# A change to a kernel

A Trainium2 kernel in raw Bass. Each change is traced through the code before it is run; then its result is given, and at the end why.

## The inputs

From the reference program:

~~~python
kernel_name = 'mk_cond_seq_d4_seqx_r4_b946c6'
~~~

The reference program's inputs, by name, type and shape:

~~~text
x: float32 [4, 512, 256]
cond_1024: float32 [4, 256]
L0_cond_norm1_w: float32 [256]
L0_cond_film1_w: float32 [256, 512]
L0_cond_film1_b: float32 [512]
L0_cond_q_w: float32 [256, 256]
L0_cond_q_b: float32 [256]
L0_cond_k_w: float32 [256, 256]
L0_cond_k_b: float32 [256]
L0_cond_v_w: float32 [256, 256]
L0_cond_v_b: float32 [256]
L0_cond_proj_w: float32 [256, 256]
L0_cond_proj_b: float32 [256]
L0_cond_norm2_w: float32 [256]
L0_cond_film2_w: float32 [256, 512]
L0_cond_film2_b: float32 [512]
L0_cond_mlp_w1: float32 [256, 1024]
L0_cond_mlp_b1: float32 [1024]
L0_cond_mlp_w2: float32 [1024, 256]
L0_cond_mlp_b2: float32 [256]
L1_cond_mat_qkv_w: float32 [768, 256]
L1_cond_q_bias: float32 [256]
L1_cond_v_bias: float32 [256]
L1_cond_scale_mul: float32 [1, 16, 1, 1]
L1_cond_proj_w: float32 [256, 256]
L1_cond_proj_b: float32 [256]
L1_cond_ada_w: float32 [1536, 256]
L1_cond_ada_b: float32 [1536]
L1_cond_fc1_w: float32 [1024, 256]
L1_cond_fc1_b: float32 [1024]
L1_cond_fc2_w: float32 [256, 1024]
L1_cond_fc2_b: float32 [256]
L2_cond_Wqkv: float32 [256, 768]
L2_cond_bqkv: float32 [768]
L2_cond_Wproj: float32 [256, 256]
L2_cond_bproj: float32 [256]
L2_cond_W1: float32 [256, 1024]
L2_cond_b1: float32 [1024]
L2_cond_W2: float32 [1024, 256]
L2_cond_b2: float32 [256]
L2_cond_Wt: float32 [256, 1536]
L2_cond_bt: float32 [1536]
L2_cond_g1: float32 [256]
L2_cond_be1: float32 [256]
L2_cond_g2: float32 [256]
L2_cond_be2: float32 [256]
L3_cond_ln_g: float32 [256]
L3_cond_ln_b: float32 [256]
L3_cond_Wg: float32 [256, 256]
L3_cond_bg: float32 [256]
L3_cond_Wb: float32 [256, 256]
L3_cond_bb: float32 [256]
L3_cond_Wqkv: float32 [768, 256]
L3_cond_bqkv: float32 [768]
L3_cond_Wp: float32 [256, 256]
L3_cond_bp: float32 [256]
L3_cond_W1: float32 [1024, 256]
L3_cond_b1: float32 [1024]
L3_cond_W2: float32 [256, 1024]
L3_cond_b2: float32 [256]
~~~

## The kernel

This version passes the check below. Parts that the changes do not touch are left out, as marked.

~~~python
from contextlib import ExitStack
import concourse.bass as bass
from concourse import mybir
F32 = mybir.dt.float32
F32R = mybir.dt.float32r
ALU = mybir.AluOpType
ACT = mybir.ActivationFunctionType
AX_X = mybir.AxisListType.X
LAYERS, BATCH, TOK, DIM, HID = 4, 4, 512, 256, 1024
HEADS, HD = 16, 16
P = 128
CH = DIM // P
TT = TOK // P
MT = HID // P
# ... lines 15 to 20 stand in the diff
EPS = (1e-6, 1e-6, 1e-5, 1e-5)
SCALE = (DIM ** -0.5, 1.0, HD ** -0.5, 1.0)
C_Q, C_K, C_V, C_B1, C_MB, C_G, C_BE, N_COL = 0, 2, 4, 6, 14, 22, 26, 30
R_PB, R_FB, R_GB, R_QK, R_SM, R_LG, R_LB = 0, 1024, 1792, 3328, 3840, 3856, 4112
N_ROW = 4368
def layer(j):
    return j // BATCH
def batch(j):
# ... lines 29 to 143 stand in the diff
    _count[_s[0]] = _count.get(_s[0], 0) + 1
    NTH[_s] = _count[_s[0]]
    if _s[0] in RINGED:
        USE[_s] = len(USES)
        USES.append(_s)
def nth(kind, a, i=0):
    return NTH[(kind, a, i)]
def use(kind, a, i=0):
    return USE[(kind, a, i)] + 1
def cond_blocks_kernel(nc, x, cond, cols, rows, wqkv, wp, w1, w2, wmod, wgate, out):
    x_v = x.rearrange("b (t p) d -> p b t d", p=P)
    out_v = out.rearrange("b (t p) d -> p b t d", p=P)
    with ExitStack() as ctx:
        def sb(name, shape, dt=F32):
            return ctx.enter_context(nc.sbuf_tensor(name, shape, dt))
        def sem(name):
            return ctx.enter_context(nc.semaphore(name))
        X = sb("X", [P, BATCH * TT, DIM])
        ident = sb("ident", [P, P])
        colv = sb("colv", [P, LAYERS, N_COL])
        rowv = sb("rowv", [P, N_ROW])
        condT = sb("condT", [P, CH, BATCH])
        condS = sb("condS", [P, CH, BATCH])
        condE = sb("condE", [P, CH, BATCH])
        condR = sb("condR", [P, CH, BATCH])
        smrow = sb("smrow", [P, HEADS])
        wqkv_s = sb("wqkv_s", [P, CH, 3 * DIM])
        wp_s = sb("wp_s", [P, CH, DIM])
        w1_s = sb("w1_s", [P, CH, HID])
        w2_s = sb("w2_s", [P, MT, DIM])
        wmod_s = sb("wmod_s", [P, CH, 4 * DIM])
        wgate_s = sb("wgate_s", [P, CH, 2 * DIM])
# ... lines 176 to 182 stand in the diff
        postT = sb("postT", [P, CH, TOK])
        qk = sb("qk", [P, 4, TOK])
        sq = sb("sq", [P, TOK])
        qh = sb("qh", [P, 2, TOK], F32R)
        ql = sb("ql", [P, 2, TOK], F32R)
        kh = sb("kh", [P, 2, TOK], F32R)
        kl = sb("kl", [P, 2, TOK], F32R)
        SQ = [sb(f"SQ{i}", [P, 2, TOK], F32R) for i in range(4)]
        SK = [sb(f"SK{i}", [P, 2, TOK], F32R) for i in range(4)]
        VW = HEADS * (HD + 1)
        V = [sb(f"V{i}", [P, TT, VW + 16]) for i in range(2)]
# ... lines 194 to 200 stand in the diff
        mv = sb("mv", [P, 2, TT, 2])
        var = sb("var", [P, 2, TT])
        rstd = sb("rstd", [P, 2, TT])
        mhalf = sb("mhalf", [P, 2 * HEADS])
        ss = sb("ss", [P, TT, 2 * HEADS])
# ... lines 206 to 211 left out
        ST = [ctx.enter_context(nc.psum_tensor(f"ST{i}", [P, 2 * TOK], F32)) for i in range(2)]
        AVB = ctx.enter_context(nc.psum_tensor("AVB", [P, TOK], F32))
        ring = [ctx.enter_context(nc.psum_tensor(f"ring{i}", [P, TOK], F32)) for i in range(RING)]
        def bank(kind, a, i=0):
            return ring[USE[(kind, a, i)] % RING]
        kinds = sorted({s[0] for s in PLAN if not s[0].startswith("load") and s[0] != "stack"})
        done = {k: sem("done_" + k) for k in kinds}
        pe_ring = sem("pe_ring")
        pe_scores = sem("pe_scores")
        pe_av = sem("pe_av")
        pe_s0 = sem("pe_s0")
        unit_out = sem("unit_out")
        hi_ready = sem("hi_ready")
        sq_ready = sem("sq_ready")
        var1, var2 = sem("var1"), sem("var2")
        rstd1, rstd2 = sem("rstd1"), sem("rstd2")
        ss_ready = sem("ss_ready")
# ... lines 229 to 245 stand in the diff
        def STACK_IN(u):
            return 16 * 12 * ((u - UNITS * BATCH) // 4 + 1)
        def SHIFT_IN(u):
            return 16 * 2 * ((u - UNITS * BATCH) // 2 + 1)
        def slot_free(eng, u):
            if u - 4 >= UNITS * BATCH:
                eng.wait_ge(pe_scores, nth("scores", u - 4, 2 * TT - 1))
        def unit_job(u):
            return u // UNITS
        def wcond(l):
            return condS if l in (1, 2) else condT
# ... lines 257 to 283 stand in the diff
                        sp.wait_ge(pe_ring, use("gate", a * BATCH - 1))
                    sp.dma_start(wgate_s[:, :, :], wgate[a - 1].rearrange("(c p) n -> p c n", p=P)).then_inc(in_gate, 16)
                elif kind == "stack":
                    j, g = divmod(a, UNITS)
                    sp.wait_ge(done["k"], nth("k", j, 1))
                    sp.wait_ge(done["q"], nth("q", j, 1))
                    slot_free(sp, a)
                    sp.wait_ge(const_ready, 1)
# ... lines 292 to 305 left out
                elif kind == "final":
                    sp.wait_ge(done["final"], nth("final", a, i))
                    sp.dma_start(out_v[:, batch(a), i], tok2[:, i, :]).then_inc(out_sem, 16)
            sp.wait_ge(out_sem, 16 * BATCH * TT)
        @block.tensor
        def _(pe):
            def claim(kind, a, i):
                n = USE[(kind, a, i)]
                if n >= RING:
                    k, b, m = USES[n - RING]
# ... lines 316 to 337 stand in the diff
                elif kind in ("hT1", "hT2"):
                    src = tok1 if kind == "hT1" else tok2
                    norm = "norm1" if kind == "hT1" else "norm2"
                    pe.wait_ge(done[norm], nth(norm, a))
                    for t in range(TT):
                        mm = pe.transpose(o[:, t * P:(t + 1) * P], src[:, t, i * P:(i + 1) * P], ident[:, :])
                elif kind == "v":
                    for t in range(2):
                        for c in range(CH):
                            tok = (2 * i + t) * P
                            mm = pe.matmul(o[:, t * DIM:(t + 1) * DIM], hT[:, c, tok:tok + P],
                                           wqkv_s[:, c, 2 * DIM:3 * DIM], start=(c == 0), stop=(c == CH - 1))
                elif kind == "qktok":
                    for c in range(CH):
                        mm = pe.matmul(o[:, :], hT[:, c, i * P:(i + 1) * P], wqkv_s[:, c, 0:2 * DIM],
                                       start=(c == 0), stop=(c == CH - 1))
                elif kind in ("q", "k"):
                    off = DIM * (kind == "k") + i * P
                    if layer(a) == 1:
                        pe.wait_ge(done["qknorm"], nth("qknorm", a, TT - 1))
                        for t in range(TT):
                            mm = pe.transpose(o[:, t * P:(t + 1) * P], qk[:, t, off:off + P], ident[:, :])
                    else:
                        for c in range(CH):
                            mm = pe.matmul(o[:, :], wqkv_s[:, c, off:off + P], hT[:, c, :],
                                           start=(c == 0), stop=(c == CH - 1))
                elif kind == "max":
# ... lines 365 to 368 left out
                    mm = pe.matmul(o[:, :], SQ[a % 4][r:r + KS, n // 2, c * P:(c + 1) * P],
                                   SK[a % 4][r:r + KS, n // 2, :], start=True, stop=True)
                elif kind == "shift":
                    pe.wait_ge(done["max"], nth("max", a, 15))
                    mm = pe.transpose(o[0:16, 0:P], m16[:, a % 2, :], ident[:, :])
                elif kind == "scores":
                    n, c, h = nth("scores", a, i) - 1, i // 2, i % 2
                    if i == 0:
                        pe.wait_ge(shifted[a % 2], SHIFT_IN(a))
# ... lines 378 to 384 stand in the diff
                                       SK[a % 4][r:r + KS + 1, h, c * P:(c + 1) * P],
                                       SQ[a % 4][r:r + KS + 1, h, :], start=True, stop=True)
                    mm.then_inc(pe_scores, 1)
                    continue
                elif kind == "av":
# ... lines 390 to 395 left out
                    for n in range(4):
# ... lines 397 to 399 left out
                        mm = pe.matmul(AVB[32 * n:32 * n + 32, :], V[j % 2][:, i, (HD + 1) * h:(HD + 1) * h + 32],
# ... lines 401 to 404 left out
                elif kind == "scores0":
# ... lines 406 to 409 left out
                    if t >= 2:
                        pe.wait_ge(exp0, t - 1)
                    for c in range(CH):
                        mm = pe.matmul(ST[t % 2][:, 0:TOK], qk[:, c, i * P:(i + 1) * P], qk[:, 2 + c, :],
                                       start=(c == 0), stop=(c == CH - 1))
# ... lines 415 to 421 stand in the diff
                    pe.wait_ge(done["pT0"], nth("pT0", a, TT - 1))
                    pe.wait_ge(done["v"], nth("v", a, 1))
                    for t in range(TT):
                        mm = pe.matmul(o[:, :], V[a % 2][:, t, i * P:(i + 1) * P], gT[:, t, :],
                                       start=(t == 0), stop=(t == TT - 1))
                elif kind == "oT1":
                    pe.wait_ge(unit_out, UNITS * (a + 1 - BATCH))
                    for g in range(UNITS):
                        mm = pe.transpose(o[:, g * P:(g + 1) * P], oU[:, g, i * P:(i + 1) * P], ident[:, :])
                elif kind == "oT2":
                    pe.wait_ge(done["oT1"], nth("oT1", a, TT - 1))
                    for t in range(TT):
                        mm = pe.transpose(o[:, t * P:(t + 1) * P], tok2[:, t, i * P:(i + 1) * P], ident[:, :])
                elif kind == "proj":
# ... lines 436 to 440 left out
                    for t in range(2):
                        tok = (2 * i + t) * P
                        for c in range(CH):
                            src = postT[:, c, tok:tok + P] if multi(a) else oU[:, 2 + c, tok:tok + P]
                            mm = pe.matmul(o[:, t * DIM:(t + 1) * DIM], src, wp_s[:, c, :],
                                           start=(c == 0), stop=(c == CH - 1))
                elif kind == "fc1":
                    pe.wait_ge(done["hT2"], nth("hT2", a, CH - 1))
                    for c in range(CH):
                        mm = pe.matmul(o[:, :], w1_s[:, c, i * P:(i + 1) * P], postT[:, c, :],
# ... lines 451 to 471 stand in the diff
                    n = 2 * second + i
                    if not second and a > 0 and i == 0:
                        act.wait_ge(pe_ring, use("v", a - 1, 1))
                    if second and i == 0:
                        act.wait_ge(pe_ring, use("proj", a, 1))
                        if a > 0:
                            act.wait_ge(pe_ring, use("fc1", a - 1, MT - 1))
# ... lines 479 to 482 left out
                elif kind == "v":
# ... lines 484 to 490 left out
                    if multi(a):
                        if layer(a) == 1 and batch(a) < 2 and i == 0:
                            act.wait_ge(done["vones"], batch(a) + 1)
                        for t in range(2):
                            dst = V[a % 2][:, 2 * i + t, 0:VW].rearrange("p (h e) -> p h e", e=HD + 1)[:, :, 0:HD]
                            ins = act.activation(dst, src[:, t * DIM:(t + 1) * DIM].rearrange("p (h d) -> p h d", d=HD),
                                                 ACT.Copy)
                        ins.then_inc(done["v"], 1)
# ... lines 499 to 505 stand in the diff
                        act.wait_ge(ss_ready, t)
                    act.activation(sq[:, :], qk[:, i, :], ACT.Square).then_inc(sq_ready, 1)
                elif kind in ("q", "k"):
                    l = layer(a)
# ... lines 510 to 526 left out
                elif kind == "scores":
# ... lines 528 to 531 left out
                    elif n == 0:
                        act.wait_ge(pe_ring, use("pT0", BATCH - 1, TT - 1))
                    act.activation(probs[:, n % 4, :], ST[n % 2][:, :], ACT.Exp,
                                   scale=SCALE[layer(unit_job(a))]).then_inc(done["scores"], 1)
                elif kind == "scores0":
                    t = nth("scores0", a, i) - 1
# ... lines 538 to 549 stand in the diff
                                   bank(kind, a, i)[:, :].rearrange("p (k q) -> p k q", k=TT),
                                   ACT.Copy).then_inc(done[kind], 1)
                elif kind == "av0":
                    act.wait_ge(pe_ring, use(kind, a, i))
                    if a > 0:
                        act.wait_ge(pe_ring, use("proj", a - 1, 1))
                    act.activation(oU[:, 2 + i, :], bank(kind, a, i)[:, :], ACT.Identity,
                                   bias=colv[:, 0, C_V + i:C_V + i + 1]).then_inc(done[kind], 1)
# ... lines 558 to 565 left out
                elif kind == "oT2":
                    l = layer(a)
                    act.wait_ge(pe_ring, use(kind, a, i))
                    if i == 0 and layer(a - 1) < LAYERS - 1:
                        act.wait_ge(pe_ring, use("fc1", a - 1, MT - 1))
                    elif i == 0:
                        act.wait_ge(pe_ring, use("proj", a - 1, 1))
                    act.activation(postT[:, i, :], bank(kind, a, i)[:, :], ACT.Identity,
                                   bias=colv[:, l, C_V + i:C_V + i + 1],
                                   scale=(1.0 if l < LAYERS - 1 else DIM ** -0.5)).then_inc(done[kind], 1)
                elif kind == "fc1":
# ... lines 577 to 583 stand in the diff
                                   bias=colv[:, layer(a), C_B1 + i:C_B1 + i + 1]).then_inc(done[kind], 1)
        @block.vector
        def _(dve):
            n_seq = [0]
            def link(ins):
                n_seq[0] += 1
                ins.then_inc(dve_seq, 1)
                dve.wait_ge(dve_seq, n_seq[0])
            for i in range(4):
                nc.vector.memset(SK[i][:, :, :].bitcast(F32), 1.0)
            link(nc.vector.memset(mhalf[:, :], -0.5))
# ... lines 595 to 606 stand in the diff
                    if l >= 2:
                        dve.wait_ge(done["hT2"], nth("hT2", (l - 1) * BATCH - 1, CH - 1))
                    mb = colv[:, l, C_MB:C_MB + n].unsqueeze(2).to_broadcast([P, n, BATCH])
                    link(nc.vector.tensor_tensor(modr[:, 0:n, :], bank(kind, a)[:, 0:n * BATCH].rearrange(
                        "p (m b) -> p m b", b=BATCH), mb, ALU.add))
                    for s in range(n // 4):
# ... lines 613 to 619 left out
                        ins = nc.vector.tensor_tensor(modb[:, q, 2 * s:2 * s + 2, :], sc, sh, ALU.add)
                    ins.then_inc(done["mod"], 1)
                elif kind == "vones":
                    dve.wait_ge(pe_ring, use("av0", a - 2, 1))
                    nc.vector.memset(V[a % 2][:, :, :], 1.0).then_inc(done[kind], 1)
# ... lines 625 to 633 stand in the diff
                    w = int(kind == "stat2")
                    l, b = layer(a), batch(a)
                    if w:
                        dve.wait_ge(done["proj"], nth("proj", a, 1))
# ... lines 638 to 644 stand in the diff
                    for t in range(TT):
                        ins = nc.vector.bn_aggr(mv[:, w, t, :], stats[:, w, t, :])
                    if l == 0:
                        link(ins)
                        link(nc.vector.tensor_tensor(var[:, w, :], mv[:, w, :, 0], mv[:, w, :, 0], ALU.mult))
                        ins = nc.vector.tensor_tensor(var[:, w, :], var[:, w, :], mv[:, w, :, 1], ALU.add)
# ... lines 651 to 671 left out
                elif kind == "qktok":
                    dve.wait_ge(pe_ring, use(kind, a, i))
                    if a == BATCH:
                        dve.wait_ge(pe_s0, nth("scores0", BATCH - 1, TT - 1))
                    else:
# ... lines 677 to 682 stand in the diff
                        dve.wait_ge(done["qkss"], nth("qkss", a - 1, TT - 1))
                    nc.vector.tensor_reduce(ss[:, i, :], sq[:, :].rearrange("p (h d) -> p h d", d=HD),
                                            AX_X, ALU.add).then_inc(ss_ready, 1)
                elif kind == "qknorm":
                    dve.wait_ge(done["qkss"], nth("qkss", a, i))
                    r = rs[:, i, :].unsqueeze(2).to_broadcast([P, 2 * HEADS, HD])
                    v = qk[:, i, :].rearrange("p (h d) -> p h d", d=HD)
                    nc.vector.tensor_tensor(v, v, r, ALU.mult).then_inc(done[kind], 1)
# ... lines 691 to 712 left out
                elif kind == "shift":
# ... lines 714 to 716 left out
                    nc.vector.tensor_copy(cT[:, a % 2, :], bank(kind, a)[0:16, 0:P]).then_inc(done["shift"], 1)
                elif kind == "scores0":
                    t = nth(kind, a, i) - 1
                    dve.wait_ge(pe_s0, t + 1)
                    if t >= TT:
                        dve.wait_ge(exp0, t + 1 - TT)
# ... lines 723 to 732 stand in the diff
                        dve.wait_ge(pe_ring, use("hT2", a - 1, CH - 1))
                    elif i == 0:
                        dve.wait_ge(out_sem, 16 * nth("final", a - 1, TT - 1))
                    b = bank(kind, a, i)[:, :].rearrange("p (h e) -> p h e", e=32)
                    link(nc.vector.reciprocal(rcp[:, i % 2, :], b[:, :, HD]))
                    nc.vector.tensor_tensor(tok2[:, i, :].rearrange("p (h d) -> p h d", d=HD), b[:, :, 0:HD],
                                            rcp[:, i % 2, :].unsqueeze(2).to_broadcast([P, HEADS, HD]), ALU.mult
                                            ).then_inc(done[kind], 1)
                elif kind in ("proj", "fc2"):
# ... lines 742 to 756 stand in the diff
            def link(ins):
                n_seq[0] += 1
                ins.then_inc(pool_seq, 1)
                pool.wait_ge(pool_seq, n_seq[0])
# ... lines 761 to 764 left out
            for kind, a, i in PLAN:
                if kind in ("stat1", "stat2"):
# ... lines 767 to 769 left out
                    if a > 0:
                        pool.wait_ge(done["norm2" if w else "norm1"], nth("norm2" if w else "norm1", a - 1))
                    link(nc.gpsimd.tensor_scalar(rstd[:, w, :], src, EPS[l], None, ALU.add))
                    nc.gpsimd.tensor_tensor(rstd[:, w, :], rstd[:, w, :], mhalf[:, 0:TT], ALU.pow
# ... lines 774 to 780 stand in the diff
                    link(nc.gpsimd.tensor_tensor(rs[:, i, :], ss[:, i, :], mhalf[:, :], ALU.pow))
                    nc.gpsimd.tensor_tensor(rs[:, i, 0:HEADS], rs[:, i, 0:HEADS], smrow[:, :], ALU.mult
# ... lines 783 to 813 stand in the diff
    import numpy as np
    import concourse.bacc as bacc
    from concourse.bass_utils import run_bass_kernel_spmd
# ... lines 817 to 820 left out
    def parts(w, order):
# ... lines 822 to 852 left out
    cols = np.stack([np.concatenate([bqkv[l], b1[l], modbias[l], *ga[l]]).reshape(N_COL, P).T
                     for l in range(LAYERS)], axis=1)
    rows = np.concatenate([
# ... lines 856 to 863 left out
    for name, a in host.items():
        a = np.ascontiguousarray(a)
        arrays[f"in_{name}"] = a
        args.append(nc.dram_tensor(f"in_{name}", a.shape, mybir.dt.from_np(a.dtype), kind="ExternalInput").ap())
# ... lines 868 to 871 left out
~~~

## The check

Each version is built for the chip and then run in the instruction-level simulator with its race detector on. The run must end, and the outputs must be finite and agree with the reference within bounds. A version can fail by a data race, a semaphore race, a deadlock, NaN or inf, wrong values, a read of memory that it has not written, or a refusal by the build. The simulator fills memory that was never written with NaN and refuses most reads of bytes that still belong to an earlier tile.

## Change 1, to the kernel above

~~~diff
--- before.py
+++ after.py
@@ -15,6 +15,7 @@
 UNITS = HEADS // 4
 JOBS = LAYERS * BATCH
 TICKS = UNITS * TT
+LEAD = 6
 RING = 3
 BLK = 64
 KS = 3 * HD
@@ -29,115 +30,158 @@
     return j % BATCH
 def multi(j):
     return layer(j) > 0
+def prep(j):
+    at = {t: [] for t in range(TICKS)}
+    if j >= JOBS:
+        return at
+    at[0] += [("stat1", j, 0)]
+    at[1] += [("norm1", j, 0)]
+    at[2] += [("hT1", j, c) for c in range(CH)]
+    if layer(j) == 1:
+        at[3] += [("qktok", j, 0), ("qktok", j, 1)]
+        at[4] += [("qkss", j, 0), ("qktok", j, 2), ("qkss", j, 1), ("qktok", j, 3)]
+        at[5] += [("v", j, 0), ("qkss", j, 2)]
+        at[6] += [("v", j, 1), ("qkss", j, 3)]
+        at[7] += [("qknorm", j, t) for t in range(TT)]
+        at[8] += [(x, j, i) for i in range(2) for x in "qk"]
+        at[8] += [("stack", UNITS * j, 0)]
+    else:
+        at[3] += [("q", j, 0), ("k", j, 0)]
+        at[4] += [("q", j, 1)]
+        at[5] += [("k", j, 1)]
+        at[6] += [("v", j, 0)]
+        at[7] += [("v", j, 1)]
+        at[6] += [("stack", UNITS * j, 0)]
+    at[9] += [("stack", UNITS * j + 1, 0)]
+    at[12] += [("stack", UNITS * j + 2, 0)]
+    return at
+def post(j):
+    at = {t: [] for t in range(TICKS)}
+    if multi(j):
+        at[1] += [("oT1", j, c) for c in range(TT)]
+        at[2] += [("oT2", j, c) for c in range(CH)]
+    at[3] += [("proj", j, 0)]
+    at[4] += [("proj", j, 1)]
+    at[5] += [("stat2", j, 0)]
+    at[6] += [("norm2", j, 0)]
+    if layer(j) < LAYERS - 1:
+        at[8] += [("hT2", j, c) for c in range(CH)]
+        for m, t in enumerate((8, 9, 9, 10, 10, 11, 11, 12)):
+            at[t] += [("fc1", j, m)]
+        for t in range(TT):
+            at[12 + t] += [("fc2", j, t)]
+    else:
+        for t in range(TT):
+            at[7 + t] += [("final", j, t)]
+    return at
+def spread(main, rest):
+    out, n = [], 0
+    for i, step in enumerate(main):
+        out.append(step)
+        upto = len(rest) * (i + 1) // len(main)
+        out += rest[n:upto]
+        n = upto
+    return out + rest[n:]
+def single_window(w):
+    j, n = w - 1, w + 1
+    steps = [("scores0", w, 0), ("scores0", w, 1)]
+    hT = [("hT1", n, c) for c in range(CH)]
+    proj = [("proj", j, 0), ("proj", j, 1)] if j >= 0 else []
+    steps += proj[:1] + [("soft0", w, 0), ("scores0", w, 2)] + proj[1:] + [("soft0", w, 1), ("scores0", w, 3)]
+    steps += hT[:1] + [("soft0", w, 2)] + hT[1:] + [("soft0", w, 3)]
+    if j >= 0:
+        steps += [("stat2", j, 0)]
+    pT = [("pT0", w, t) for t in range(TT)]
+    if layer(n) == 0:
+        steps += spread(pT, [("q", n, 0), ("k", n, 0), ("q", n, 1), ("k", n, 1)])
+        if j >= 0:
+            steps += [("norm2", j, 0)]
+        steps += [("v", n, 0), ("v", n, 1)]
+    else:
+        steps += spread(pT, [("qktok", n, 0), ("qktok", n, 1), ("qkss", n, 0), ("qktok", n, 2)])
+        steps += [("vones", n, 0), ("norm2", j, 0), ("qkss", n, 1), ("qktok", n, 3), ("qkss", n, 2)]
+        steps += [("v", n, 0), ("qkss", n, 3), ("v", n, 1)]
+    steps += [("av0", w, 0), ("av0", w, 1)]
+    fc1, fc2, stat = [], [], []
+    if j >= 0:
+        steps += [("hT2", j, c) for c in range(CH)]
+        fc1 = [("fc1", j, m) for m in range(MT)]
+        fc2 = [("fc2", j, t) for t in range(TT)]
+    if n + 1 < BATCH + 1:
+        stat = [("stat1", n + 1, 0), ("norm1", n + 1, 0)]
+    if layer(n) == 0:
+        steps += fc1[:4] + stat[:1] + fc1[4:] + stat[1:] + fc2
+        return steps
+    u = UNITS * n
+    steps += fc1[:2] + [("qknorm", n, t) for t in range(TT)] + fc1[2:4]
+    steps += [(x, n, i) for i in range(2) for x in "qk"] + [("stack", u, 0), ("stack", u + 1, 0), ("stack", u + 2, 0)]
+    steps += fc1[4:]
+    steps += spread(fc2, [("max", u, i) for i in range(16)])
+    steps += [("shift", u, 0)] + [("max", u + 1, i) for i in range(8)]
+    return steps
+def multi_window(w):
+    before, after = post(w - 1), prep(w + 1)
+    plan, last = [], layer(w) == LAYERS - 1
+    for t in range(TICKS):
+        g, c = divmod(t, TT)
+        rest = before[t] + after[t]
+        if t == 0:
+            rest = [("stack", UNITS * w + 3, 0)] + rest
+        if t == 3 and w == BATCH:
+            rest = [("vones", w + 1, 0)] + rest
+        if t == 11:
+            rest += [("gate", w, 0)]
+        if batch(w) == 2 and not last:
+            if t == 13:
+                rest += [("modrow", layer(w) + 1, i) for i in range(mod_rows(layer(w) + 1))]
+            if t == 14:
+                rest += [("mod", layer(w) + 1, 0)]
+        v = t + LEAD
+        u = UNITS * w + v // TT
+        maxima = [("max", u, 4 * (v % TT) + n) for n in range(4)] if u < UNITS * JOBS else []
+        if v % TT == 0 and UNITS * w + v // TT - 1 < UNITS * JOBS:
+            rest = [("shift", u - 1, 0)] + rest
+        s = [("scores", UNITS * w + g, 2 * c + h) for h in range(2)]
+        if t > 0:
+            av = [("av", UNITS * w + (t - 1) // TT, (t - 1) % TT)]
+        else:
+            av = [("av", UNITS * w - 1, TT - 1)] if w > BATCH else []
+        if maxima:
+            main = [s[0], maxima[0]] + av + [maxima[1], s[1], maxima[2], maxima[3]]
+        else:
+            main = s[:1] + av + s[1:]
+        plan += spread(main, rest)
+        if t == 7 and batch(w) == 2 and not last:
+            plan.append(("load_qkv", layer(w) + 1, 0))
+        if t == 15 and batch(w) == 0:
+            plan.append(("load_post", layer(w), 0))
+        if t == 15 and batch(w) == 2 and layer(w) < LAYERS - 2:
+            plan.append(("load_mod", layer(w) + 2, 0))
+        if t == 15 and batch(w) == 3 and not last:
+            plan.append(("load_gate", layer(w) + 1, 0))
+    return plan
+def mod_rows(l):
+    return 2 if l < LAYERS - 1 else 1
 def plan_steps():
-    plan = []
-    def add(kind, a, i=0):
-        plan.append((kind, a, i))
-    def prep(j):
-        at = {t: [] for t in range(TICKS)}
-        if j >= JOBS:
-            return at
-        at[0] += [("stat1", j, 0)]
-        at[1] += [("norm1", j, 0)]
-        at[2] += [("hT1", j, c) for c in range(CH)]
-        if layer(j) == 1:
-            at[3] += [("qktok", j, t) for t in range(TT)] + [("qkss", j, t) for t in range(TT)]
-            at[4] += [("qknorm", j, t) for t in range(TT)]
-            at[5] += [(x, j, i) for i in range(2) for x in "qk"]
-        else:
-            at[3] += [("q", j, 0), ("k", j, 0)]
-            at[4] += [("q", j, 1), ("k", j, 1)]
-        at[6] += [("v", j, i) for i in range(2)]
-        if multi(j):
-            at[5] += [("stack", UNITS * j, 0)]
-            at[8] += [("stack", UNITS * j + 1, 0)]
-            at[12] += [("stack", UNITS * j + 2, 0)]
-        return at
-    def post(j):
-        at = {t: [] for t in range(TICKS)}
-        if j < 0:
-            return at
-        if multi(j):
-            at[1] += [("oT1", j, c) for c in range(TT)]
-            at[2] += [("oT2", j, c) for c in range(CH)]
-        at[5] += [("proj", j, i) for i in range(2)]
-        at[6] += [("stat2", j, 0)]
-        at[7] += [("norm2", j, 0)]
-        if layer(j) < LAYERS - 1:
-            at[8] += [("hT2", j, c) for c in range(CH)]
-            at[9] += [("fc1", j, m) for m in range(MT // 2)]
-            at[10] += [("fc1", j, m) for m in range(MT // 2, MT)]
-            at[12] += [("fc2", j, 0)]
-            at[13] += [("fc2", j, 1)]
-        else:
-            at[8] += [("final", j, t) for t in range(TT)]
-        return at
-    def weave(attention, maxima, rest):
-        if not attention or not maxima:
-            plan.extend(attention + maxima + rest)
-            return
-        cut = len(rest) // 2
-        scores, av = attention[:2], attention[2:]
-        parts = [scores[:1], maxima[:1], scores[1:], maxima[1:2], rest[:cut], maxima[2:3], av,
-                 rest[cut:], maxima[3:]]
-        for part in parts:
-            plan.extend(part)
-    add("load_mod", 0)
-    add("load_qkv", 0)
-    add("load_post", 0)
-    add("mod", 0)
-    add("load_mod", 1)
-    first = prep(0)
-    for t in range(TICKS):
-        plan.extend(first[t])
-    for w in range(JOBS + 1):
-        before, after = post(w - 1), prep(w + 1)
-        for t in range(TICKS):
-            rest = before[t] + after[t]
-            attention, maxima = [], []
-            g, c = divmod(t, TT)
-            if w < JOBS and multi(w):
-                if t == 0:
-                    add("stack", UNITS * w + 3)
-                attention += [("scores", UNITS * w + g, 2 * c + h) for h in range(2)]
-            if t > 0 and w < JOBS and multi(w):
-                attention += [("av", UNITS * w + (t - 1) // TT, (t - 1) % TT)]
-            if t == 0 and w > BATCH:
-                attention += [("av", UNITS * w - 1, TT - 1)]
-            u = UNITS * w + g + 2
-            if UNITS * BATCH <= u < UNITS * JOBS:
-                maxima = [("max", u, 4 * c + n) for n in range(4)]
-            if c == 0 and UNITS * BATCH <= u - 1 < UNITS * JOBS:
-                rest = [("shift", u - 1, 0)] + rest
-            if w < BATCH:
-                if t < TT:
-                    rest = [("scores0", w, t)] + rest
-                if 2 <= t < 2 + TT:
-                    rest = [("pT0", w, t - 2)] + rest
-                if t in (7, 8):
-                    rest = [("av0", w, t - 7)] + rest
-            if t == 3 and w in (BATCH - 1, BATCH):
-                rest = [("vones", w + 1, 0)] + rest
-            if w < JOBS:
-                last = layer(w) == LAYERS - 1
-                if t == 11 and multi(w):
-                    rest += [("gate", w, 0)]
-                if t == 14 and batch(w) == 2 and not last:
-                    rest += [("mod", layer(w) + 1, 0)]
-            weave(attention, maxima, rest)
-            if w < JOBS:
-                if t == 7 and batch(w) == 2 and not last:
-                    add("load_qkv", layer(w) + 1)
-                if t == 14 and batch(w) == 0 and multi(w):
-                    add("load_post", layer(w))
-                if t == 15 and batch(w) == 2 and layer(w) < LAYERS - 2:
-                    add("load_mod", layer(w) + 2)
-                if t == 15 and batch(w) == 3 and not last:
-                    add("load_gate", layer(w) + 1)
+    plan = [("load_mod", 0, 0), ("load_qkv", 0, 0), ("load_post", 0, 0), ("stat1", 0, 0), ("norm1", 0, 0),
+            ("modrow", 0, 0), ("modrow", 0, 1), ("mod", 0, 0), ("load_mod", 1, 0), ("load_gate", 1, 0)]
+    plan += [s for t in range(2, TICKS) for s in prep(0)[t] if s[0] != "stack"]
+    plan += [("stat1", 1, 0), ("norm1", 1, 0)]
+    for w in range(BATCH):
+        plan += single_window(w)
+        if w == 0:
+            plan.append(("headscale", 1, 0))
+        if w == 2:
+            plan += [("load_qkv", 1, 0), ("modrow", 1, 0), ("modrow", 1, 1), ("mod", 1, 0), ("load_mod", 2, 0)]
+    for w in range(BATCH, JOBS):
+        plan += multi_window(w)
+    plan.append(("av", UNITS * JOBS - 1, TT - 1))
+    for steps in post(JOBS - 1).values():
+        plan += steps
     return plan
 PLAN = plan_steps()
 RINGED = ("hT1", "v", "qktok", "q", "k", "max", "shift", "oT1", "oT2", "proj", "hT2", "fc1",
-          "fc2", "gate", "mod", "pT0", "av0")
+          "fc2", "gate", "modrow", "mod", "pT0", "av0")
 NTH, USE, USES = {}, {}, []
 _count = {}
 for _s in PLAN:
@@ -176,7 +220,8 @@
         modr = sb("modr", [P, 8, BATCH])
         mods = sb("mods", [P, 2, 4, BATCH])
         modb = sb("modb", [P, 2, 4, BATCH])
-        gates = sb("gates", [P, BATCH, 2 * DIM])
+        mrow = sb("mrow", [BATCH, 4 * DIM])
+        gates = sb("gates", [P, 2, 2 * DIM])
         tok1 = sb("tok1", [P, TT, DIM])
         tok2 = sb("tok2", [P, TT, DIM])
         hT = sb("hT", [P, CH, TOK])
@@ -194,7 +239,7 @@
         probs = sb("probs", [P, 4, 2 * TOK])
         oU = sb("oU", [P, UNITS, TOK])
         gT = sb("gT", [P, MT, TOK])
-        tmp = sb("tmp", [P, 2, 2, DIM])
+        tmp = sb("tmp", [P, TT, DIM])
         m16 = sb("m16", [P, 2, 16])
         cT = sb("cT", [16, 2, P], F32R)
         stats = sb("stats", [P, 2, TT, 6])
@@ -229,17 +274,17 @@
         nb_ready = sem("nb_ready")
         exp0 = sem("exp0")
         y1, y2 = sem("y1"), sem("y2")
-        gate_ready = sem("gate_ready")
         stacked = [sem(f"stacked{i}") for i in range(4)]
         shifted = [sem(f"shifted{i}") for i in range(2)]
         x_in = [sem(f"x_in{b}") for b in range(BATCH)]
-        small_in = sem("small_in")
+        cond_in, cols_in, rows_in = sem("cond_in"), sem("cols_in"), sem("rows_in")
         in_qkv, in_post, in_mod, in_gate = sem("in_qkv"), sem("in_post"), sem("in_mod"), sem("in_gate")
         out_sem = sem("out_sem")
         dve_seq, act_seq, pool_seq = sem("dve_seq"), sem("act_seq"), sem("pool_seq")
         const_ready = sem("const_ready")
         cond_ready = sem("cond_ready")
         e_ready = sem("e_ready")
+        clip_ready = sem("clip_ready")
         def post_loads(l):
             return 3 if l < LAYERS - 1 else 1
         POST_IN = [16 * sum(post_loads(i) for i in range(l + 1)) for l in range(LAYERS)]
@@ -257,27 +302,29 @@
         block = ctx.enter_context(nc.Block())
         @block.sync
         def _(sp):
-            sp.dma_start(colv[:, :, :], cols).then_inc(small_in, 16)
-            sp.dma_start(condT[:, :, :], cond.rearrange("(c p) b -> p c b", p=P)).then_inc(small_in, 16)
-            sp.dma_start(rowv[:, :], rows.partition_broadcast(P)).then_inc(small_in, 16)
-            for b in range(BATCH):
-                sp.dma_start(X[:, b * TT:(b + 1) * TT, :], x_v[:, b]).then_inc(x_in[b], 16)
+            sp.dma_start(condT[:, :, :], cond.rearrange("(c p) b -> p c b", p=P)).then_inc(cond_in, 16)
+            sp.dma_start(colv[:, :, :], cols).then_inc(cols_in, 16)
+            sp.dma_start(X[:, 0:TT, :], x_v[:, 0]).then_inc(x_in[0], 16)
             for kind, a, i in PLAN:
                 if kind == "load_qkv":
                     if a > 0:
                         j = (a - 1) * BATCH + 3
                         sp.wait_ge(pe_ring, use("v", j, 1))
                     sp.dma_start(wqkv_s[:, :, :], wqkv[a].rearrange("(c p) n -> p c n", p=P)).then_inc(in_qkv, 16)
+                    if a == 0:
+                        sp.dma_start(rowv[:, :], rows.partition_broadcast(P)).then_inc(rows_in, 16)
+                        for b in range(1, BATCH):
+                            sp.dma_start(X[:, b * TT:(b + 1) * TT, :], x_v[:, b]).then_inc(x_in[b], 16)
                 elif kind == "load_post":
                     if a > 0:
-                        sp.wait_ge(pe_ring, use("fc2", a * BATCH - 1, 1))
+                        sp.wait_ge(pe_ring, use("fc2", a * BATCH - 1, TT - 1))
                     sp.dma_start(wp_s[:, :, :], wp[a].rearrange("(c p) n -> p c n", p=P)).then_inc(in_post, 16)
                     if a < LAYERS - 1:
                         sp.dma_start(w1_s[:, :, :], w1[a].rearrange("(c p) n -> p c n", p=P)).then_inc(in_post, 16)
                         sp.dma_start(w2_s[:, :, :], w2[a].rearrange("(m p) n -> p m n", p=P)).then_inc(in_post, 16)
                 elif kind == "load_mod":
                     if a > 0:
-                        sp.wait_ge(pe_ring, use("mod", a - 1))
+                        sp.wait_ge(pe_ring, use("modrow", a - 1, mod_rows(a - 1) - 1))
                     sp.dma_start(wmod_s[:, :, :], wmod[a].rearrange("(c p) n -> p c n", p=P)).then_inc(in_mod, 16)
                 elif kind == "load_gate":
                     if a > 1:
@@ -316,22 +363,26 @@
                     pe.wait_ge({"proj": y1, "fc2": y2}.get(k, done[k]), nth(k, b, m))
                 return ring[n % RING]
             pe.wait_ge(const_ready, 1)
-            pe.wait_ge(small_in, 48)
             for kind, a, i in PLAN:
                 o = claim(kind, a, i) if kind in RINGED else None
                 mm = None
                 if kind in ("q", "k", "qktok", "v"):
                     pe.wait_ge(done["hT1"], nth("hT1", a, CH - 1))
                     pe.wait_ge(in_qkv, 16 * (layer(a) + 1))
-                if kind == "mod":
+                if kind == "modrow":
                     pe.wait_ge(in_mod, 16 * (a + 1))
                     pe.wait_ge(cond_ready, 1)
-                    for m in range(8 if a < LAYERS - 1 else 4):
-                        for c in range(CH):
-                            mm = pe.matmul(o[:, BATCH * m:BATCH * m + BATCH], wmod_s[:, c, m * P:(m + 1) * P],
-                                           wcond(a)[:, c, :], start=(c == 0), stop=(c == CH - 1))
+                    for c in range(CH):
+                        mm = pe.matmul(o[0:BATCH, :], wcond(a)[:, c, :], wmod_s[:, c, i * TOK:(i + 1) * TOK],
+                                       start=(c == 0), stop=(c == CH - 1))
+                elif kind == "mod":
+                    pe.wait_ge(done["modrow"], nth("modrow", a, mod_rows(a) - 1))
+                    for m in range(4 * mod_rows(a)):
+                        mm = pe.transpose(o[:, BATCH * m:BATCH * (m + 1)], mrow[:, m * P:(m + 1) * P],
+                                          ident[0:BATCH, 0:BATCH])
                 elif kind == "gate":
                     pe.wait_ge(in_gate, 16 * layer(a))
+                    pe.wait_ge(cond_ready, 1)
                     for c in range(CH):
                         mm = pe.matmul(o[:, :], wcond(layer(a))[:, c, batch(a):batch(a) + 1].to_broadcast([P, P]),
                                        wgate_s[:, c, :], start=(c == 0), stop=(c == CH - 1))
@@ -378,7 +429,7 @@
                     if n >= 2:
                         pe.wait_ge(done["scores"], n - 1)
                     else:
-                        pe.wait_ge(done["scores0"], nth("scores0", BATCH - 1, TT - 1))
+                        pe.wait_ge(exp0, BATCH * TT)
                     for par in range(2):
                         r = BLK * par
                         mm = pe.matmul(ST[h][:, par * TOK:(par + 1) * TOK],
@@ -415,7 +466,7 @@
                     mm.then_inc(pe_s0, 1)
                     continue
                 elif kind == "pT0":
-                    pe.wait_ge(done["scores0"], nth("scores0", a, i))
+                    pe.wait_ge(done["soft0"], nth("soft0", a, i))
                     for t in range(TT):
                         mm = pe.transpose(o[:, t * P:(t + 1) * P], probs[:, i, t * P:(t + 1) * P], ident[:, :])
                 elif kind == "av0":
@@ -451,21 +502,27 @@
                                        start=(c == 0), stop=(c == CH - 1))
                 elif kind == "fc2":
                     pe.wait_ge(done["fc1"], nth("fc1", a, MT - 1))
-                    for t in range(2):
-                        tok = (2 * i + t) * P
-                        for m in range(MT):
-                            mm = pe.matmul(o[:, t * DIM:(t + 1) * DIM], gT[:, m, tok:tok + P], w2_s[:, m, :],
-                                           start=(m == 0), stop=(m == MT - 1))
+                    for m in range(MT):
+                        mm = pe.matmul(o[:, 0:DIM], gT[:, m, i * P:(i + 1) * P], w2_s[:, m, :],
+                                       start=(m == 0), stop=(m == MT - 1))
                 if mm is not None:
                     mm.then_inc(pe_ring, 1)
         @block.scalar
         def _(act):
-            act.wait_ge(small_in, 48)
+            act.wait_ge(cond_in, 16)
             act.activation(condE[:, :, :], condT[:, :, :], ACT.Exp, scale=-1.0).then_inc(e_ready, 1)
-            act.wait_ge(cond_ready, 1)
-            act.activation(smrow[:, :], smrow[:, :], ACT.Exp).then_inc(e_ready, 1)
+            act.wait_ge(cols_in, 16)
             for kind, a, i in PLAN:
-                if kind in ("hT1", "hT2"):
+                if kind == "headscale":
+                    act.wait_ge(clip_ready, 1)
+                    act.activation(smrow[:, :], smrow[:, :], ACT.Exp).then_inc(done[kind], 1)
+                elif kind == "modrow":
+                    act.wait_ge(pe_ring, use(kind, a, i))
+                    if a > 0:
+                        act.wait_ge(pe_ring, use("mod", a - 1))
+                    act.activation(mrow[:, i * TOK:(i + 1) * TOK], bank(kind, a, i)[0:BATCH, :], ACT.Copy
+                                   ).then_inc(done[kind], 1)
+                elif kind in ("hT1", "hT2"):
                     l, b, second = layer(a), batch(a), kind == "hT2"
                     act.wait_ge(pe_ring, use(kind, a, i))
                     act.wait_ge(done["mod"], nth("mod", l))
@@ -499,7 +556,7 @@
                     else:
                         act.activation(V[a % 2][:, 2 * i:2 * i + 2, 0:DIM],
                                        src[:, :].rearrange("p (t d) -> p t d", t=2), ACT.Copy).then_inc(done["v"], 1)
-                elif kind == "qktok":
+                elif kind == "qkss":
                     t = nth(kind, a, i) - 1
                     act.wait_ge(done["qktok"], t + 1)
                     if t >= 1:
@@ -538,12 +595,13 @@
                     act.wait_ge(nb_ready, t + 1)
                     if t >= TT:
                         act.wait_ge(pe_ring, use("pT0", a - 1, i))
+                        act.wait_ge(done["soft0"], nth("soft0", a - 1, i))
                     act.activation(probs[:, i, 0:TOK], ST[t % 2][:, 0:TOK], ACT.Exp, bias=nb0[:, i:i + 1],
                                    scale=SCALE[0], accum_out=sum0[:, i:i + 1]).then_inc(exp0, 1)
                 elif kind == "pT0":
                     act.wait_ge(pe_ring, use(kind, a, i))
                     if a > 1:
-                        act.wait_ge(pe_ring, use("fc2", a - 2, 1))
+                        act.wait_ge(pe_ring, use("fc2", a - 2, TT - 1))
                     if a > 0:
                         act.wait_ge(pe_ring, use("av0", a - 1, 1))
                     act.activation(gT[:, 0:TT, i * P:(i + 1) * P],
@@ -577,7 +635,7 @@
                     act.wait_ge(pe_ring, use(kind, a, i))
                     if i == 0:
                         if a > 0:
-                            act.wait_ge(pe_ring, use("fc2", a - 1, 1))
+                            act.wait_ge(pe_ring, use("fc2", a - 1, TT - 1))
                         if a + 1 < BATCH:
                             act.wait_ge(pe_ring, use("av0", a + 1, 1))
                     act.activation(gT[:, i, :], bank(kind, a, i)[:, :], ACT.Gelu,
@@ -595,12 +653,16 @@
             dve.wait_ge(e_ready, 1)
             link(nc.vector.tensor_scalar(condR[:, :, :], condE[:, :, :], 1.0, None, ALU.add))
             link(nc.vector.reciprocal(condE[:, :, :], condR[:, :, :]))
-            nc.vector.tensor_tensor(condS[:, :, :], condT[:, :, :], condE[:, :, :], ALU.mult)
-            nc.vector.tensor_scalar(smrow[:, :], rowv[:, R_SM:R_SM + HEADS], LOG100, None, ALU.min)
-            nc.vector.tensor_scalar(colv[:, LAYERS - 1, C_V:C_V + 2], colv[:, LAYERS - 1, C_V:C_V + 2],
-                                    DIM ** -0.5, None, ALU.mult).then_inc(cond_ready, 1)
+            nc.vector.tensor_tensor(condS[:, :, :], condT[:, :, :], condE[:, :, :], ALU.mult).then_inc(cond_ready, 1)
+            dve.wait_ge(cols_in, 16)
             for kind, a, i in PLAN:
-                if kind == "mod":
+                if kind == "headscale":
+                    nc.vector.tensor_scalar(colv[:, LAYERS - 1, C_V:C_V + 2], colv[:, LAYERS - 1, C_V:C_V + 2],
+                                            DIM ** -0.5, None, ALU.mult)
+                    dve.wait_ge(rows_in, 16)
+                    nc.vector.tensor_scalar(smrow[:, :], rowv[:, R_SM:R_SM + HEADS], LOG100, None, ALU.min
+                                            ).then_inc(clip_ready, 1)
+                elif kind == "mod":
                     l, q = a, a % 2
                     n = 8 if l < LAYERS - 1 else 4
                     dve.wait_ge(pe_ring, use(kind, a))
@@ -625,9 +687,11 @@
                 elif kind == "gate":
                     l, b = layer(a), batch(a)
                     dve.wait_ge(pe_ring, use(kind, a))
-                    if l >= 2:
-                        dve.wait_ge(done["fc2"], nth("fc2", a - BATCH, 1))
-                    nc.vector.tensor_tensor(gates[:, b, :], bank(kind, a)[:, :],
+                    if a - 2 >= BATCH and layer(a - 2) < LAYERS - 1:
+                        dve.wait_ge(done["fc2"], nth("fc2", a - 2, TT - 1))
+                    elif a - 2 >= BATCH:
+                        dve.wait_ge(done["final"], nth("final", a - 2, TT - 1))
+                    nc.vector.tensor_tensor(gates[:, a % 2, :], bank(kind, a)[:, :],
                                             rowv[:, R_GB + 512 * (l - 1):R_GB + 512 * l], ALU.add
                                             ).then_inc(done["gate"], 1)
                 elif kind in ("stat1", "stat2"):
@@ -638,7 +702,7 @@
                     elif l == 0:
                         dve.wait_ge(x_in[b], 16)
                     else:
-                        dve.wait_ge(done["fc2"], nth("fc2", a - BATCH, 1))
+                        dve.wait_ge(done["fc2"], nth("fc2", a - BATCH, TT - 1))
                     for t in range(TT):
                         ins = nc.vector.bn_stats(stats[:, w, t, :], X[:, TT * b + t, :])
                     link(ins)
@@ -677,6 +741,7 @@
                         dve.wait_ge(pe_ring, use("k", a - 1, 1))
                     nc.vector.tensor_tensor(qk[:, i, :], bank(kind, a, i)[:, :], rowv[:, R_QK:R_QK + TOK],
                                             ALU.add).then_inc(done[kind], 1)
+                elif kind == "qkss":
                     t = nth(kind, a, i) - 1
                     dve.wait_ge(sq_ready, t + 1)
                     if a > BATCH and i == 0:
@@ -723,10 +788,11 @@
                     link(nc.vector.tensor_reduce(nm0[:, i:i + 1], ST[t % 2][:, 0:TOK], AX_X, ALU.max, negate=True))
                     nc.vector.tensor_scalar(nb0[:, i:i + 1], nm0[:, i:i + 1], SCALE[0], None, ALU.mult
                                             ).then_inc(nb_ready, 1)
-                    dve.wait_ge(exp0, t + 1)
+                elif kind == "soft0":
+                    dve.wait_ge(exp0, nth(kind, a, i))
                     link(nc.vector.reciprocal(rc0[:, i:i + 1], sum0[:, i:i + 1]))
                     nc.vector.tensor_scalar(probs[:, i, 0:TOK], probs[:, i, 0:TOK], rc0[:, i:i + 1], None,
-                                            ALU.mult).then_inc(done["scores0"], 1)
+                                            ALU.mult).then_inc(done["soft0"], 1)
                 elif kind == "oT1":
                     dve.wait_ge(pe_ring, use(kind, a, i))
                     if i == 0 and layer(a - 1) < LAYERS - 1:
@@ -742,15 +808,20 @@
                     l = layer(a)
                     dve.wait_ge(pe_ring, use(kind, a, i))
                     if kind == "fc2":
-                        dve.wait_ge(done["proj"], nth("proj", a, i))
+                        dve.wait_ge(done["proj"], nth("proj", a, i // 2))
                     elif a > 0 and layer(a - 1) < LAYERS - 1:
-                        dve.wait_ge(done["fc2"], nth("fc2", a - 1, i))
+                        dve.wait_ge(done["fc2"], nth("fc2", a - 1, 2 * i + 1))
                     elif a > 0:
                         dve.wait_ge(done["proj"], nth("proj", a - 1, i))
                     off = (R_PB if kind == "proj" else R_FB) + DIM * l
-                    nc.vector.tensor_tensor(tmp[:, i, :, :], bank(kind, a, i)[:, :].rearrange("p (t d) -> p t d", t=2),
-                                            rowv[:, off:off + DIM].unsqueeze(1).to_broadcast([P, 2, DIM]), ALU.add
-                                            ).then_inc(y1 if kind == "proj" else y2, 1)
+                    if kind == "proj":
+                        nc.vector.tensor_tensor(tmp[:, 2 * i:2 * i + 2, :],
+                                                bank(kind, a, i)[:, :].rearrange("p (t d) -> p t d", t=2),
+                                                rowv[:, off:off + DIM].unsqueeze(1).to_broadcast([P, 2, DIM]), ALU.add
+                                                ).then_inc(y1, 1)
+                    else:
+                        nc.vector.tensor_tensor(tmp[:, i, :], bank(kind, a, i)[:, 0:DIM], rowv[:, off:off + DIM],
+                                                ALU.add).then_inc(y2, 1)
         @block.gpsimd
         def _(pool):
             n_seq = [0]
@@ -774,7 +845,7 @@
                                             ).then_inc(rstd2 if w else rstd1, 1)
                 elif kind == "qkss":
                     pool.wait_ge(ss_ready, nth(kind, a, i))
-                    pool.wait_ge(e_ready, 2)
+                    pool.wait_ge(done["headscale"], 1)
                     if a > BATCH:
                         pool.wait_ge(done["qknorm"], nth("qknorm", a - 1, i))
                     link(nc.gpsimd.tensor_scalar(ss[:, i, :], ss[:, i, :], 1e-24, None, ALU.max))
@@ -783,31 +854,32 @@
                                             ).then_inc(done[kind], 1)
                 elif kind in ("proj", "fc2"):
                     l, b = layer(a), batch(a)
+                    n, t = (2, 2 * i) if kind == "proj" else (1, i)
                     pool.wait_ge(y1 if kind == "proj" else y2, nth(kind, a, i))
+                    y = tmp[:, t:t + n, :]
                     if l in (1, 2):
                         pool.wait_ge(done["gate"], nth("gate", a))
                         off = 0 if kind == "proj" else DIM
-                        g = gates[:, b, off:off + DIM].unsqueeze(1).to_broadcast([P, 2, DIM])
-                        link(nc.gpsimd.tensor_tensor(tmp[:, i, :, :], tmp[:, i, :, :], g, ALU.mult))
-                    xs = X[:, TT * b + 2 * i:TT * b + 2 * i + 2, :]
+                        g = gates[:, a % 2, off:off + DIM].unsqueeze(1).to_broadcast([P, n, DIM])
+                        link(nc.gpsimd.tensor_tensor(y, y, g, ALU.mult))
+                    xs = X[:, TT * b + t:TT * b + t + n, :]
                     if kind == "proj":
                         pool.wait_ge(done["norm1"], nth("norm1", a))
                     else:
                         pool.wait_ge(done["norm2"], nth("norm2", a))
-                    nc.gpsimd.tensor_tensor(xs, xs, tmp[:, i, :, :], ALU.add).then_inc(done[kind], 1)
+                    nc.gpsimd.tensor_tensor(xs, xs, y, ALU.add).then_inc(done[kind], 1)
                     if l == LAYERS - 1 and i == 0:
                         pool.wait_ge(done["gate"], nth("gate", a))
-                        gm, bt = gates[:, b, 0:DIM], gates[:, b, DIM:2 * DIM]
-                        if True:
-                            link(nc.gpsimd.tensor_tensor(sq[:, 0:DIM], gm, rowv[:, R_LB:R_LB + DIM], ALU.mult))
-                            nc.gpsimd.tensor_tensor(gm, gm, rowv[:, R_LG:R_LG + DIM], ALU.mult)
-                            link(nc.gpsimd.tensor_tensor(bt, bt, sq[:, 0:DIM], ALU.add))
+                        gm, bt = gates[:, a % 2, 0:DIM], gates[:, a % 2, DIM:2 * DIM]
+                        link(nc.gpsimd.tensor_tensor(sq[:, 0:DIM], gm, rowv[:, R_LB:R_LB + DIM], ALU.mult))
+                        nc.gpsimd.tensor_tensor(gm, gm, rowv[:, R_LG:R_LG + DIM], ALU.mult)
+                        link(nc.gpsimd.tensor_tensor(bt, bt, sq[:, 0:DIM], ALU.add))
                 elif kind == "final":
                     l, b = layer(a), batch(a)
                     pool.wait_ge(done["norm2"], nth("norm2", a))
                     t = tok2[:, i, :]
-                    link(nc.gpsimd.tensor_tensor(t, t, gates[:, b, 0:DIM], ALU.mult))
-                    link(nc.gpsimd.tensor_tensor(t, t, gates[:, b, DIM:2 * DIM], ALU.add))
+                    link(nc.gpsimd.tensor_tensor(t, t, gates[:, a % 2, 0:DIM], ALU.mult))
+                    link(nc.gpsimd.tensor_tensor(t, t, gates[:, a % 2, DIM:2 * DIM], ALU.add))
                     nc.gpsimd.tensor_tensor(t, t, X[:, TT * b + i, :], ALU.add).then_inc(done["final"], 1)
 LOG100 = 4.605170185988092
 def kernel(**inputs):
~~~

### Trace

1. Hunks in order.
 - LEAD = 6. The plan is rewritten as `prep`, `post`, `spread`, `single_window` and `multi_window`. `modrow` joins RINGED.
 - Buffers: `mrow` [4,1024] is new, `gates` goes from 4 slots to 2, and `tmp` becomes [P,4,256].
 - Semaphores: `small_in` splits into `cond_in`, `cols_in`, `rows_in`. `clip_ready` is new and `gate_ready` goes. `done` gains headscale, modrow and soft0.
 - SP: loads are reordered, with new waits on `modrow` and `fc2 ... TT - 1`.
 - PE: the `small_in` wait goes. modrow/mod run through `mrow`, gate waits `cond_ready`, scores wait `exp0`, pT0 waits soft0, and fc2 has four steps.
 - ACT: headscale, modrow, the squares under `qkss`, and scores0 with a soft0 wait.
 - DVE: headscale, gates slot `a % 2`, the qkss/qktok split, soft0, and per-tile fc2.
 - Pool: `y` slices and the two-slot gates.

2. Does every reader that lost `small_in` still wait? ACT waits `cond_in` 16, writes condE, and increments e_ready. DVE waits e_ready 1, reads condT, and writes condS with cond_ready. PE reads condT or condS only in modrow and gate, both after `pe.wait_ge(cond_ready, 1)`. ACT and DVE wait `cols_in` before the plan. Closed for cond and cols.

3. rowv: DVE reads it in headscale, and after that in proj, fc2, qktok and gate. Window 0 has j = -1, so it has no proj, and n = 1 is layer 0, so it has no qktok. headscale follows window 0 and DVE waits `rows_in` there, before proj(0) in window 1. Pool reads rowv only after done gate, which comes from DVE. Closed.

4. headscale chain: DVE clips smrow and increments clip_ready. ACT waits 1, takes Exp and increments done headscale, and Pool waits that before reading smrow. The colv write for layer 3 precedes the clip on the DVE queue, which the Trainium skill calls strict FIFO. ACT passes clip_ready long before job 12 uses that column.

5. modrow: output `o[0:BATCH, :]` is 4 x 512 fp32, one bank. Stationary is [128,4], moving is [128,512]. ACT copies to mrow in SBUF, and for a > 0 first waits the PE count of mod a-1. mod waits done modrow of `mod_rows(a) - 1`: two rows give 8 transposes, layer 3 gives one row and 4 transposes over mrow columns 0..511. DVE reads n*4 columns with n = 8 or 4, so the counts agree. Each transpose takes [4,128] with `ident[0:4,0:4]` into [128,4], which is legal.

6. wmod_s reload: load_mod 1 waits modrow (0,1), load_mod 2 waits (1,1), and load_mod 3 in window 6 at t=15 waits (2,1), planned at t=13. in_mod reaches 16, 32, 48, 64 one load at a time. mods slot a%2: mod 3 in window 10 waits hT2(7), which ran in window 8.

7. Other loads.
 - load_qkv 1 after window 2 waits v(3,1), planned in window 2. load_qkv 2 comes after t=7 of window 6; v(7,1) is at t=6.
 - load_post 1 after t=15 of window 4 waits fc2(3,3), planned at t=15.
 - load_gate 2 waits gate 7, at t=11 of window 7.
 All look backward in the plan, so SP cannot block on a future step.

8. Single windows: does removing the DVE wait after nb0 break softmax? Plan: s0, s1, soft 0, s2, soft 1, s3, soft 2, soft 3. PE for t=2 waits exp0 1, freeing ST[0]; the DVE max read precedes nb_ready and so the exp. ACT for t>=4 waits both pT0(a-1,i) on PE and done soft0(a-1,i), covering probs and sum0. nb0 is guarded by DVE's `exp0, t + 1 - TT`. The first multi scores wait exp0 16, which is 4*4 increments, so both ST tensors are free. ACT's n == 0 exp waits pT0(3,3).

9. gT and oU in window w: pT0(w) writes gT after fc2(w-2,3) and av0(w-1,1). fc1(w-1) waits av0(w,1) and fc2(w-2,3). fc1(3) waits fc2(2,3), which PE issues after av0(3,1). av0(w) writes oU after proj(w-1,1), earlier in the same window. Closed.

10. qkss: one sq buffer. ACT qkss t waits done qktok t+1 and ss_ready t, DVE waits sq_ready t+1, and Pool waits ss_ready. In window 3 the ring order is p0,k0,p1,k1,p2,p3,k2,k3,v0,v1; p2 claims k0's bank, p3 claims p1's and k3 claims p2's. DVE's qkss0 needs ACT past p2, whose bank needs only k0, already passed by DVE. No cycle.

11. LEAD: window 3 ends with 16 + 8 maxima, six ticks. Window 4 t=0 has v=6, u=17, tiles 8..11, so none is missing or doubled. Shift 17 comes at t=2 and scores 17 at t=4. In window 15 maxima end at t=9 and shift 63 falls at t=10 (v=16); at t=14 the name would be 64, excluded. Stack 4j is at t=6 or 8 of window j-1, its maxima at t=10; stack 4j+3 at t=0 of window j, its maxima at t=6. slot_free at t=9 and t=12 asks for scores ending at t=7 and t=11.

12. Can `shifted[a % 2]` be met by two shifts? Shift u+2 is six ticks after the start of scores u, on a PE that has already passed its wait for shift u. Closed.

13. tmp: fc2 i waits proj i//2, the Pool reader of slice i. Next proj i waits fc2(a-1, 2i+1), covering slices 2i and 2i+1. y2 counts four per job and Pool and claim use nth, so they agree. X: stat1(a) waits fc2(a-4,3); stat1(4) sits in window 2, fc2(0) in window 1.

14. gates, two slots: is gate a written over live data? Gate 6 waits fc2(4,3), finished in window 5. Gate 13 waits fc2(11,3), in window 12. Gate 14 waits final(12,3), in window 13. Pool's increment follows its last gate read. Gates 4 and 5 have no earlier user. Closed.

15. vones(4) is in window 3 before v(4), and vones(5) at t=3 of window 4 before v(5) at t=5; they wait av0(2) and av0(3). The last av of job w-1 is kept at t=0 and, for unit 63, after the loop; post(15) follows. Space: gates loses 4096 bytes per partition, mrow adds 4096, tmp is unchanged.

16. Left-out lines hold the waits for qh/ql, V, m16 and cT, plus unit output. The printed plan keeps their producers earlier than their consumers. The riskiest new access is the gates slot reused after two jobs, closed by `nth("fc2", a - 2, TT - 1)` and the final branch. No fault was found, so the forecast is a pass, with residual risk in unseen waits.

Verdict before the run: it passes the check (chance of passing: 83 in 100).

### Result

The version passed the check.

## Why change 1 passed

A near version deadlocked:

~~~text
DeadlockException: Deadlock detected!
simulate(): machine quiescent with 17 timeline(s) still parked — deadlock:
  core 0 I-10825: parked on SemWait { wait: SyncWait { sync_type: semaphore, id: 137, ant_name: Some("sq_ready"), wait_mode: sem_ge_imm, wait_value: Some(4), wait_reg: None }, receive_overhead_ns: 7 }
  core 0 I-13703: parked on SemWait { wait: SyncWait { sync_type: semaphore, id: 142, ant_name: Some("ss_ready"), wait_mode: sem_ge_imm, wait_value: Some(4), wait_reg: None }, receive_overhead_ns: 8 }
[cut]
~~~

From that version to this one:

~~~diff
--- before.py
+++ after.py
@@ -100,5 +100,5 @@
     else:
         steps += spread(pT, [("qktok", n, 0), ("qktok", n, 1), ("qkss", n, 0), ("qktok", n, 2)])
-        steps += [("norm2", j, 0), ("qkss", n, 1), ("qktok", n, 3), ("qkss", n, 2)]
+        steps += [("vones", n, 0), ("norm2", j, 0), ("qkss", n, 1), ("qktok", n, 3), ("qkss", n, 2)]
         steps += [("v", n, 0), ("qkss", n, 3), ("v", n, 1)]
     steps += [("av0", w, 0), ("av0", w, 1)]
@@ -114,5 +114,5 @@
         return steps
     u = UNITS * n
-    steps += fc1[:2] + [("vones", n, 0)] + [("qknorm", n, t) for t in range(TT)] + fc1[2:4]
+    steps += fc1[:2] + [("qknorm", n, t) for t in range(TT)] + fc1[2:4]
     steps += [(x, n, i) for i in range(2) for x in "qk"] + [("stack", u, 0), ("stack", u + 1, 0), ("stack", u + 2, 0)]
     steps += fc1[4:]
~~~

The place most easily broken is the point in window 3 where the squares and V steps of job 4 interleave. ACT's `v` branch, for i == 0, layer 1 and `batch(a) < 2`, runs `act.wait_ge(done["vones"], batch(a) + 1)`, so it needs 1 for job 4. The plan then has `("v", n, 0), ("qkss", n, 3), ("v", n, 1)`: ACT can take its fourth square, which raises `sq_ready` to 4, only after `v` (4,0). DVE's `qkss` 3 waits `sq_ready` at t + 1 = 4. In this version `("vones", n, 0)` stands before `qkss` 1, so DVE issues the memset before it can block. Its own wait, PE's `av0` (2,1), lies a window back.

The near version put `vones` after `fc1[:2]`, behind `qkss` 3. ACT then waits for `vones`, DVE waits for the square queued behind ACT's `v`, and neither moves. The message shows `sq_ready` parked at 4 and `ss_ready` parked at 4, which fit DVE and its Pool follower. ACT's wait on `done["vones"]` is in the cut part, so it is likely, not shown. The rule comes from the code: each engine's stream follows PLAN in order, so a producer step must not stand behind a step that needs the waiting engine's later work, queued behind its wait.

The trace in hindsight. The forecast was right. Step 15 decides it, with "vones(4) is in window 3 before v(4)", though it gives no reason why that order matters. Step 10 is thin: its "No cycle" rests on `qkss` 0 and the ring claims, and it never follows `qkss` 3 behind ACT's `v` (4,0), the one spot where the near version stopped. Step 16 rests on left-out waits for qh/ql, V, m16, cT and unit output; the pass settles those doubts for the simulator only, and a chip run is not run.

To carry over. When a plan shared by in-order engines is re-interleaved, for each moved step check that every step its consumer's engine waits for stands in the plan before any step where the producing engine needs that consumer's later work.
